# A change to a kernel

A Trainium2 kernel in raw Bass. Each change is traced through the code before it is run; then its result is given, and at the end why.

## The inputs

From the reference program:

~~~python
kernel_name = 'mk_adj_preln_d2_adj_r2_3a23d5'
_drawn_inputs = setup_inputs
def setup_inputs(seed: int=0):
    np.random.seed(seed)
    _w = jnp.asarray
    def _rec_inputs():
        import jax
        import jax.numpy as jnp
        _gk = jax.random.key(seed)
        x = -0.000929 + 1 * jax.random.normal(jax.random.fold_in(_gk, 1), (4096, 128), jnp.float32)
        _a = jax.random.bernoulli(jax.random.fold_in(_gk, 2), 0.00390625, (4096, 4096))
        _a = jnp.logical_or(_a, jnp.eye(4096, dtype=bool))
        _af = _a.astype(jnp.float32)
        adj = _af
        return (x, adj)
    x, adj = _rec_inputs()
    def _L0_gnn_setup():
        import jax, jax.numpy as jnp
        import numpy as np
        N, DIN, DOUT = (4096, 128, 128)
        NEG = -9000000000000000.0
        ALPHA = 0.2
        key = jax.random.key(seed)
        kx, ka, kw, ks, kr = jax.random.split(key, 5)
        X = jax.random.normal(kx, (N, DIN), dtype=jnp.float32)
        A = (jax.random.uniform(ka, (N, N)) < 0.01).astype(jnp.float32)
        A = A.at[jnp.arange(N), jnp.arange(N)].set(1.0)
        lim_w = float(np.sqrt(6.0 / (DIN + DOUT)))
        W = jax.random.uniform(kw, (DOUT, DIN), jnp.float32, -lim_w, lim_w)
        b = jnp.zeros((DOUT,), jnp.float32)
        lim_a = float(np.sqrt(6.0 / (DOUT + 1)))
        a_s = jax.random.uniform(ks, (DOUT, 1), jnp.float32, -lim_a, lim_a)
        a_r = jax.random.uniform(kr, (DOUT, 1), jnp.float32, -lim_a, lim_a)
        return {'X': X, 'A': A, 'W': W, 'b': b, 'a_s': a_s, 'a_r': a_r}
    _L0_gnn_all = _L0_gnn_setup()
    _L0_gnn_in = {k: v for k, v in _L0_gnn_all.items() if k in ('W', 'b', 'a_s', 'a_r')}
    del _L0_gnn_all
    def _L1_gnn_setup():
        import jax, jax.numpy as jnp
        import numpy as np
        N, D = (4096, 128)
        EDGE_PROB = 0.005
        COS_EPS = 1e-08
        key = jax.random.key(seed)
        kx, ka = jax.random.split(key)
        x = jax.random.normal(kx, (N, D), dtype=jnp.float32)
        adj = (jax.random.uniform(ka, (N, N)) < EDGE_PROB).astype(jnp.float32)
        return {'t': jnp.float32(0.0), 'x': x, 'adj': adj, 'alpha': jnp.float32(0.5), 'beta': jnp.float32(1.0)}
    _L1_gnn_all = _L1_gnn_setup()
    _L1_gnn_in = {k: v for k, v in _L1_gnn_all.items() if k in ('t', 'alpha', 'beta')}
    del _L1_gnn_all
    return {'x': x, 'adj': adj, 'L0_gnn_W': _L0_gnn_in['W'], 'L0_gnn_b': _L0_gnn_in['b'], 'L0_gnn_a_s': _L0_gnn_in['a_s'], 'L0_gnn_a_r': _L0_gnn_in['a_r'], 'L1_gnn_t': _L1_gnn_in['t'], 'L1_gnn_alpha': _L1_gnn_in['alpha'], 'L1_gnn_beta': _L1_gnn_in['beta']}
def setup_inputs(seed=0):
    import zlib
    import numpy as np
    out = dict(_drawn_inputs(seed))
    spreads = {'L0_gnn_b': (0.0, 0.1)}
    factors = {}
    for name, (base, spread) in spreads.items():
        noise = np.random.default_rng([zlib.crc32(name.encode()), seed]).standard_normal(out[name].shape)
        drawn = base * np.exp(spread * noise) if base else spread * noise
        out[name] = jnp.asarray(drawn.astype(out[name].dtype))
    for name, factor in factors.items():
        out[name] = (out[name] * factor).astype(out[name].dtype)
    return out
~~~

## The kernel

This version passes the check below. Parts that the changes do not touch are left out, as marked.

~~~python
from contextlib import ExitStack
import concourse.bass as bass
from concourse import mybir
ALU = mybir.AluOpType
ACT = mybir.ActivationFunctionType
F32 = mybir.dt.float32
F16 = mybir.dt.float16
BF16 = mybir.dt.bfloat16
U8 = mybir.dt.uint8
U16 = mybir.dt.uint16
AX = mybir.AxisListType
P = 128
SLOPE = 0.2
LN_EPS = 1e-5
COS_EPS = 1e-8
HN_SCALE = 256.0
DH_SCALE = 1024.0
H_SCALE = 64.0
EDGE = 4.0
Y_SCALE = 16.0
def gat_then_cosine_diffusion(nc, x, adjT, WT, params, out):
    N, D = x.shape
    T = N // P
    CW = 1024
    C = N // CW
    R = CW // P
    HW = CW // 2
    RH = R // 2
    A = D + 1
    BK = 3
    NT = C * T
    SLOTS = 4
    ASLOTS = 4
    TP = T // 2
    assert D == P and N == C * CW
    assert T * EDGE < 256
    def bank(r):
        return r // BK, (r % BK) * A
    BANKS = [(k, min(BK, R - BK * k)) for k in range((R + BK - 1) // BK)]
    def wait(engine, semaphore, value):
        if not (isinstance(value, int) and value <= 0):
            engine.wait_ge(semaphore, value)
    with ExitStack() as ctx:
        def sb(name, shape, dt=F32):
            return ctx.enter_context(nc.sbuf_tensor(name, shape, dt))
        def sem(name):
            return ctx.enter_context(nc.semaphore(name))
# ... lines 48 to 51 left out
        res = sb("res", [P, T, D])
# ... lines 53 to 76 left out
        def col(k):
            return sc[:, k:k + 1]
        def row(ap, t):
            return ap[:, bass.ds(t, 1), :].squeeze(1)
        def flat(ap):
            return ap.rearrange("p a b -> p (a b)")
        SHIFT = 16
        cb = cbuf[:, SHIFT:SHIFT + N]
# ... lines 85 to 104 left out
        tot = degb[:, :].bitcast(F32)[:, 0:A]
        a16 = flat(wt[:, :, :]).bitcast(BF16).rearrange("p (s i) -> p s i", s=2 * ASLOTS)
        hparts = wt[:, 1, :].bitcast(F16).rearrange("p (k t d) -> p k t d", k=2, d=D)
        ps = ctx.enter_context(nc.psum_tensor("ps", [P, 8, 512], F32))
        def area(k):
            return flat(ps[:, 2 * k:2 * k + 2, :])
        def first_bank(c):
            return 4 * (c % 2)
        def acc(fb, r, width):
            b, o = bank(r)
            return ps[:, fb + b, o:o + width]
        def accs(fb, k, n):
            return ps[:, fb + k, 0:n * A].rearrange("p (r a) -> p r a", a=A)
        def buffers(c):
            return 3 if c < C - 1 else 2
        def weights(n, c):
            b = n % buffers(c)
            return wt3 if b == 2 else wt[:, b, :]
        x_loaded = [sem(f"x_loaded{q}") for q in range(C)]
        w_loaded = sem("w_loaded")
# ... lines 125 to 153 left out
        deg_psum = sem("deg_psum")
        acc_free = sem("acc_free")
        h1_ready = sem("h1_ready")
        ssq_ready = sem("ssq_ready")
        dh_hi = sem("dh_hi")
        dh_lo = sem("dh_lo")
        a16_dve = sem("a16_dve")
        a16_act = sem("a16_act")
        a16_used = sem("a16_used")
        d_free = [sem(f"d_free{k}") for k in range(2)]
        d_step = sem("d_step")
        hn_ready = sem("hn_ready")
        hnT_psum = sem("hnT_psum")
        hnT_hi = sem("hnT_hi")
        hnT_lo = sem("hnT_lo")
        hp_hi = sem("hp_hi")
        hp_ready = sem("hp_ready")
        tot_psum = sem("tot_psum")
        z_ready = sem("z_ready")
        q_ready = sem("q_ready")
        y_ready = sem("y_ready")
        yhi_ready = sem("yhi_ready")
        ylo_ready = sem("ylo_ready")
        y_used = sem("y_used")
        sums_ready = sem("sums_ready")
        sums_kept = sem("sums_kept")
        out_ready = sem("out_ready")
        stored = sem("stored")
        xt = x.rearrange("(t p) d -> p t d", p=P)
        ot = out.rearrange("(t p) d -> p t d", p=P)
        at = adjT.rearrange("(t p) (c i) -> c t p i", p=P, i=CW)
        POW_LN0 = [q + 1 for q in range(C)]
        def POW_DIS(c):
            return C + 2 * c + 1
        def POW_LN1(c):
            return C + 2 * c + 2
        POW_NORM = (3 * C + 1, 3 * C + 2)
        FIRST_GROUPS = [(hf, 2 * q + g) for q in range(T // (2 * ASLOTS)) for hf in range(2) for g in range(2)]
        FIRST_DONE = [ASLOTS * (1 + max(k for k, (h, _) in enumerate(FIRST_GROUPS) if h == hf)) for hf in range(2)]
        LAST_TWO = len(FIRST_GROUPS) - 2
        FIRST_SET = [k % 2 if k < LAST_TWO else 0 for k in range(LAST_TWO + 2)]
        SLOT_BEFORE = [k - 2 if k <= LAST_TWO else k - 1 for k in range(LAST_TWO + 2)]
        def a16_slot(c, hf, g, s, place):
            if place is None:
                return s, (2 * c + hf) * T + g * ASLOTS + s - (ASLOTS - 1)
            return FIRST_SET[place] * ASLOTS + s, SLOT_BEFORE[place] * ASLOTS + s + 1
        G_PARTS = [(0, 2), (2, R)] + [(q * R, (q + 1) * R) for q in range(1, C)]
        block = ctx.enter_context(nc.Block())
        @block.sync
        def _(sp):
            sp.dma_start(par_sb, params).then_inc(w_loaded, 16)
            sp.dma_start(wtr[:, 0:D], WT).then_inc(w_loaded, 16)
            for q in range(C):
                sp.dma_start(res[:, q * R:(q + 1) * R, :], xt[:, q * R:(q + 1) * R, :]).then_inc(x_loaded[q], 16)
            def load(c, g, first):
                for s in range(SLOTS):
                    if not first:
                        sp.wait_ge(adj_kept, c * T + g * SLOTS + s - (SLOTS - 1))
                    sp.dma_start(stage[:, s, :], at[c, g * SLOTS + s]).then_inc(stage_loaded[s], 16)
            load(0, 0, True)
            with sp.Fori(1, T // SLOTS) as g:
                load(0, g, False)
            with sp.Fori(1, C) as c:
                with sp.Fori(0, T // SLOTS) as g:
                    load(c, g, False)
            pieces = [(c * R, (c + 1) * R) for c in range(C - 1)] + [(T - R, T - RH), (T - RH, T)]
            for k, (t0, t1) in enumerate(pieces):
                sp.wait_ge(out_ready, k + 1)
                sp.dma_start(ot[:, t0:t1, :], res[:, t0:t1, :]).then_inc(stored, 16)
            sp.wait_ge(stored, 16 * len(pieces))
        @block.gpsimd
        def _(pool):
            pool.memset(ident[:, :], 0.0).then_inc(consts_ready, 1)
            pool.memset(half[:, :], -0.5).then_inc(consts_ready, 1)
            pool.memset(ones[:, :], 1.0).then_inc(consts_ready, 1)
            pool.memset(ones16[:, :], 1.0).then_inc(consts_ready, 1)
            pool.memset(onesb[:, :], 1.0).then_inc(consts_ready, 1)
            pool.memset(hcol[:, :], H_SCALE).then_inc(consts_ready, 1)
            pool.wait_ge(consts_ready, 6)
            pool.affine_select(out=ident[:, :], in_=ident[:, :], compare_op=ALU.not_equal, fill=1.0, base=0,
                               pattern=[[-1, P]], channel_multiplier=1).then_inc(consts_ready, 1)
            chunk_cols = [slice(q * R, (q + 1) * R) for q in range(C)]
            asks = [(rstd, 0, w) for w in chunk_cols]
            for w in chunk_cols:
                asks += [(dis, 1, w), (rstd, 0, w)]
# ... lines 239 to 243 left out
        def _(act):
            def normalize(dst, t):
                return nc.scalar.activation(dst, res[:, t, :], ACT.Relu, bias=nmr[:, t:t + 1], scale=rstd[:, t:t + 1])
            act.wait_ge(wprod_ready, 1)
            nc.scalar.activation(wtr[:, D:A], ps[:, 7, 128:129], ACT.Copy).then_inc(wprod_kept, 1)
# ... lines 249 to 252 left out
            def keep(g):
                for s in range(SLOTS):
                    act.wait_ge(stage_loaded[s], 16 * g + 16)
                    nc.scalar.activation(adj8[:, g * SLOTS + s, :], stage[:, s, :], ACT.Copy,
                                         scale=EDGE).then_inc(adj_kept, 1)
# ... lines 258 to 268 left out
            def c_exp(q):
                act.wait_ge(s_psum, q + 1)
                nc.scalar.activation(cb[:, q * CW:(q + 1) * CW], area(0 if q == 0 else 2), ACT.Exp, bias=col(C_MBS),
                                     scale=-(1 - SLOPE)).then_inc(c_raw, 1)
            GC = T // SLOTS
# ... lines 274 to 277 left out
            for q in range(1, C):
                with act.Fori((2, 3, 6)[q - 1], (3, 6, 9)[q - 1]) as g:
                    keep(g)
                c_exp(q)
            def norm1(c, rows=range(R)):
                act.wait_ge(nmr_ready, 2 + c)
                for r in rows:
                    ins = normalize(h1[:, c * R + r, :], c * R + r)
                if R - 1 in rows:
                    ins.then_inc(h1_ready, 1)
            AHEAD = 5
            with act.Fori(9, GC + AHEAD) as g:
                keep(g)
            act.wait_ge(g_ready, len(G_PARTS))
            for c in range(C - 1):
                norm1(c)
                with act.Fori((c + 1) * GC + AHEAD, min((c + 2) * GC + AHEAD, C * GC)) as g:
                    keep(g)
            def dis_h(q, rows=range(R)):
                act.wait_ge(pow_done, POW_DIS(q))
                for r in rows:
                    t = q * R + r
                    ins = nc.scalar.activation(dh[:, t, 0, :], h1[:, t, :], ACT.Copy, scale=dis[:, t:t + 1])
                if R - 1 in rows:
                    ins.then_inc(dh_hi, 1)
            def squares(q):
                act.wait_ge(h1_ready, q + 1)
                if q >= 1:
                    act.wait_ge(ssq_ready, q)
                for t in range(R):
                    ins = nc.scalar.activation(area(1 + q // (C - 1))[:, t * D:(t + 1) * D], h1[:, q * R + t, :], ACT.Square,
                                               accum_out=ssq[:, q * R + t:q * R + t + 1])
                ins.then_inc(ssq_ready, 1)
            act.wait_ge(adj_kept, NT)
            for q in range(C - 1):
                dis_h(q)
            act.wait_ge(acc_free, C - 1)
            for q in range(C - 1):
                squares(q)
            def widen(c, hf, g, place=None):
                for s in range(ASLOTS // 2, ASLOTS):
                    slot, used = a16_slot(c, hf, g, s, place)
                    wait(act, a16_used, used)
                    nc.scalar.activation(a16[:, slot, :], adj8[:, c * T + g * ASLOTS + s, hf * HW:(hf + 1) * HW],
                                         ACT.Copy).then_inc(a16_act, 1)
            def make_hn(c, hf):
                for t in range(RH):
                    tile = c * R + hf * RH + t
                    ins = nc.scalar.activation(hn[:, t, :], row(h1, tile), ACT.Copy, scale=invn[:, bass.ds(tile, 1)])
                ins.then_inc(hn_ready, 1)
            def hnT_high(sub, hf):
                act.wait_ge(hnT_psum, sub)
                w = bass.ds((sub - 1) * HW, HW)
                nc.scalar.activation(hnT[:, 0, w], ps[:, 4 + hf, :], ACT.Copy).then_inc(hnT_hi, 1)
            def high_hp(c):
                nc.scalar.activation(hparts[:, 0, :, :], h1[:, bass.ds(c * R, R), :], ACT.Copy,
                                     scale=H_SCALE).then_inc(hp_hi, 1)
            def beside_diffusion(c, hf):
                widen(c, hf, 0)
                hnT_high(2 * c + hf, 1 - hf)
                for g in range(1, GC):
                    widen(c, hf, g)
                    if g == 3:
                        make_hn(c, hf)
                    if g == 4 and hf == 1:
                        high_hp(c)
            for place, (hf, g) in enumerate(FIRST_GROUPS):
                if place < 2:
                    act.wait_ge(p_used, NT - 1 + place)
                if place == 6:
                    norm1(C - 1, range(R // 2))
                if place == 7:
                    norm1(C - 1, range(R // 2, R))
                if place == 8:
                    act.wait_ge(h1_ready, C)
                    dis_h(C - 1, range(R // 2))
                if place == 9:
                    dis_h(C - 1, range(R // 2, R))
                if place == 10:
                    squares(C - 1)
                if place == 11:
                    act.wait_ge(pow_done, POW_NORM[0])
                    act.wait_ge(degb_ready, C)
                    make_hn(0, 0)
                if place == 15:
                    hnT_high(1, 0)
                    make_hn(0, 1)
                widen(0, hf, g, place)
            act.wait_ge(a16_used, LAST_TWO * ASLOTS)
            high_hp(0)
            act.wait_ge(pow_done, POW_NORM[1])
            with act.Fori(1, C) as c:
                beside_diffusion(c, 0)
                beside_diffusion(c, 1)
            hnT_high(2 * C, 1)
            def expo(n, par):
                act.wait_ge(z_ready, n + 1)
                nc.scalar.activation(area(par), area(par), ACT.Exp, bias=col(C_NB),
                                     scale=col(C_BSC)).then_inc(q_ready, 1)
            def y_high(n, par):
                act.wait_ge(y_ready, n + 1)
                wait(act, y_used, n - 1)
                nc.scalar.activation(yp[:, par, 0, :], wt[:, par, :], ACT.Copy,
                                     scale=Y_SCALE).then_inc(yhi_ready, 1)
            act.wait_ge(a16_used, 2 * NT)
            expo(0, 0)
            expo(1, 1)
            y_high(0, 0)
            expo(2, 0)
            y_high(1, 1)
            def keep_sums(c):
                wait(act, out_ready, c)
                for k, n in BANKS:
                    if k < len(BANKS) - 1:
                        act.wait_ge(sums_ready, c * (len(BANKS) - 1) + k + 1)
                    else:
                        act.wait_ge(y_used, (c + 1) * T)
                    nc.scalar.activation(fin[:, k * BK:k * BK + n, :], accs(4, k, n), ACT.Copy).then_inc(sums_kept, 1)
            for c in range(C):
                if c >= 1:
                    expo(c * T + 1, 1)
                    y_high(c * T, 0)
                    expo(c * T + 2, 0)
                    keep_sums(c - 1)
                    y_high(c * T + 1, 1)
                with act.Fori(c * TP + 1, (c + 1) * TP - (c == C - 1)) as k:
                    expo(2 * k + 1, 1)
                    y_high(2 * k, 0)
                    expo(2 * k + 2, 0)
                    y_high(2 * k + 1, 1)
            expo(NT - 1, 1)
            y_high(NT - 2, 0)
            y_high(NT - 1, 1)
        @block.tensor
        def _(pe):
# ... lines 413 to 417 left out
            def keep_clock(n):
                for _ in range(n):
                    pe.matmul(ps[:, 6, 0:P], ones16[:, :], ones16[:, :], start=True, stop=True)
            def turn_h0(q):
                pe.wait_ge(h0_ready[q], 1)
                if q >= 2:
                    pe.wait_ge(h0T_ready, q - 1)
                for t in range(R):
                    mm = pe.transpose(area(q % 2)[:, t * P:(t + 1) * P], h0[:, q * R + t, :], ident[:, :])
                mm.then_inc(h0T_psum, 1)
            def project(q):
                pe.wait_ge(h0T_ready, q + 1)
                if q == 0:
                    pe.wait_ge(wprod_kept, 4)
                if q >= 1:
                    pe.wait_ge(H_kept, q)
                for t in range(R):
                    mm = pe.matmul(acc(4, t, A), h0T[:, (q * R + t) * P:(q * R + t + 1) * P], wtr,
                                   start=True, stop=True)
                mm.then_inc(H_psum, 1)
            def scores(q):
                for f in range(CW // 512):
                    mm = pe.matmul(ps[:, (0 if q == 0 else 4) + f, :], ws_sb,
                                   h0T[:, q * CW + f * 512:q * CW + (f + 1) * 512], start=True, stop=True)
                mm.then_inc(s_psum, 1)
# ... lines 443 to 458 left out
            def attend(c, k, k0=0):
                fb = first_bank(c)
                for t in (2 * k, 2 * k + 1):
                    n = c * T + t
                    pe.wait_ge(p_ready, 2 * k0 + n + 1)
                    for r in range(R):
                        mm = pe.matmul(acc(fb, r, A), weights(n, c)[:, r * P:(r + 1) * P], row(gbuf, 2 * k0 + t),
                                       start=t == 0 and isinstance(k0, int) and r % BK == 0, stop=False,
                                       skip_group_check=True)
                    mm.then_inc(p_used, 1)
            def attend_three(c, k, k0=0):
                for m in range(k, k + 3):
                    attend(c, m, k0)
            def degrees(c):
                pe.wait_ge(degb_ready, c + 1)
                for r in range(R):
                    mm = pe.matmul(ps[:, first_bank(c) + 3, r:r + 1], degb[:, r * P:(r + 1) * P], onesb[:, 0:1],
                                   start=r == 0, stop=r == R - 1, skip_group_check=True)
                mm.then_inc(deg_psum, 1)
            for c in range(C):
                if c == 0:
                    pe.wait_ge(g_ready, 1)
                    attend(0, 0)
                    scores(1)
                    pe.wait_ge(g_ready, 2)
                    for k in range(1, 4):
                        attend(0, k)
                    for q in range(2, C):
                        pe.wait_ge(g_ready, q + 1)
                        attend_three(0, 4 + 3 * (q - 2))
                        pe.wait_ge(c_raw, q)
                        scores(q)
                    pe.wait_ge(g_ready, len(G_PARTS))
                    done = 4 + 3 * (C - 2)
                else:
                    if c == 1:
                        pe.wait_ge(c_raw, C)
                    else:
                        pe.wait_ge(acc_free, c - 1)
                    for k in range(4):
                        attend(c, k)
                        if k == 1:
                            degrees(c - 1)
                    done = 4
                with pe.Fori(0, (TP - done) // 3) as kk:
                    attend_three(c, done, 3 * kk)
            degrees(C - 1)
            def diffuse(c, hf, t, place=None):
                s = t % ASLOTS
                if place is None:
                    slot, before = s, (2 * c + hf) * (T // 2) + (t - s) // 2
                else:
                    slot, before = FIRST_SET[place] * ASLOTS + s, place * (ASLOTS // 2)
                pe.wait_ge(a16_dve if s < ASLOTS // 2 else a16_act, before + s % (ASLOTS // 2) + 1)
                if t % R == 0:
                    pe.wait_ge(dh_lo, t // R + 1)
                for r in range(RH):
                    mm = pe.matmul(ps[:, 2 * hf + r // 2, (r % 2) * 2 * D:(r % 2 + 1) * 2 * D],
                                   a16[:, slot, r * P:(r + 1) * P], dh[:, t, :, :].rearrange("p k d -> p (k d)"),
                                   start=t == 0 and r % 2 == 0, stop=t == T - 1, skip_group_check=True)
                mm.then_inc(a16_used, 1)
            def turn_hn(c, hf):
                pe.wait_ge(hn_ready, 2 * c + hf + 1)
                for t in range(RH):
                    mm = pe.transpose(ps[:, 4 + hf, t * P:(t + 1) * P], hn[:, t, :], ident[:, :])
                mm.then_inc(hnT_psum, 1)
            def diffuse_half(c, hf):
                pe.wait_ge(d_free[hf], c)
                for t in range(T - ASLOTS):
                    diffuse(c, hf, t)
                turn_hn(c, hf)
                for t in range(T - ASLOTS, T):
                    diffuse(c, hf, t)
            pe.wait_ge(acc_free, C - 1)
            pe.wait_ge(ssq_ready, C - 1)
            for k, (hf, g) in enumerate(FIRST_GROUPS):
                for s in range(ASLOTS):
                    diffuse(0, hf, g * ASLOTS + s, k)
                if g == T // ASLOTS - 1:
                    turn_hn(0, hf)
            with pe.Fori(1, C) as c:
                diffuse_half(c, 0)
                diffuse_half(c, 1)
            def cosine(c, t, n, par):
                wait(pe, y_ready, n - 1)
                if isinstance(n, int) and n < 2:
                    pe.wait_ge(d_free[par], C)
                for a, b in ((0, 0), (0, 1), (1, 0)):
                    for f in range(CW // 512):
                        mm = pe.matmul(ps[:, 2 * par + f, :], hnT[:, a, bass.ds(t * P, P)],
                                       hnT[:, b, bass.ds(c * CW + f * 512, 512)],
                                       start=(a, b) == (0, 0), stop=a == 1, skip_group_check=True)
                mm.then_inc(z_ready, 1)
            def weigh(t, n, par, c=None):
                first, last = c is not None and t == 0, c is not None and t == T - 1
                pe.wait_ge(ylo_ready, n + 1)
                for r in range(R):
                    if first and r % BK == 0:
                        wait(pe, sums_kept, ((c - 1) * len(BANKS) + r // BK + 1) if c >= 1 else 0)
                    hi, lo = (yp[:, par, k, r * P:(r + 1) * P] for k in range(2))
                    pe.matmul(acc(4, r, A), hi, hp[:, t, 0:A], start=first and r % BK == 0, stop=False,
                              skip_group_check=True)
                    pe.matmul(acc(4, r, D), hi, hp[:, t, A:A + D], start=False, stop=False, skip_group_check=True)
                    mm = pe.matmul(acc(4, r, A), lo, hp[:, t, 0:A], start=False, stop=False, skip_group_check=True)
                    if last and r % BK == BK - 1:
                        mm.then_inc(sums_ready, 1)
                mm.then_inc(y_used, 1)
# ... lines 566 to 575 left out
            AHEAD = 3
            for c in range(C):
                for t in range(4):
                    n = c * T + t
                    cosine(c, t + AHEAD, n + AHEAD, (t + AHEAD) % 2)
                    weigh(t, n, t % 2, c)
                with pe.Fori(1, T // 4 - 1) as g:
                    for s in range(4):
                        cosine(c, 4 * g + s + AHEAD, c * T + 4 * g + s + AHEAD, (s + AHEAD) % 2)
# ... lines 585 to 593 left out
        def _(dve):
            class Chain:
                def __init__(self, semaphore, base=0):
                    self.semaphore, self.base, self.k = semaphore, base, 0
                def link(self, ins):
                    self.k += 1
                    ins.then_inc(self.semaphore, 1)
                    dve.wait_ge(self.semaphore, self.base + self.k)
            pro = Chain(dve_step)
            def row_stats(c, rows):
                for t in rows:
                    ins = nc.vector.bn_stats(bst[:, t, :], res[:, c * R + t, :])
                pro.link(ins)
            def ask_rstd(c, m=0):
                for t in range(R):
                    ins = nc.vector.bn_aggr(mv[:, m, t, :], bst[:, t, :])
                pro.link(ins)
                nc.vector.tensor_scalar(pow_in[:, 0, c * R:(c + 1) * R], mv[:, m, :, 1], LN_EPS, None,
                                        ALU.add).then_inc(pow_asked, 1)
            def statistics(c, m=0):
                row_stats(c, range(R))
                ask_rstd(c, m)
            def mean_shift(c, answer, m=0):
                dve.wait_ge(pow_done, answer)
                w = slice(c * R, (c + 1) * R)
                nc.vector.scalar_tensor_tensor(out=nmr[:, w], in0=mv[:, m, :, 0], scalar=-1.0, in1=rstd[:, w],
                                               op0=ALU.mult, op1=ALU.mult).then_inc(nmr_ready, 1)
            def center(q, m):
                w = slice(q * R, (q + 1) * R)
                pro.link(nc.vector.tensor_tensor(h0[:, w, :], res[:, w, :],
                                                 mv[:, m, :, 0:1].broadcast_to([P, R, D]), ALU.subtract))
            def norm0(q):
                dve.wait_ge(pow_done, POW_LN0[q])
                w = slice(q * R, (q + 1) * R)
                nc.vector.scalar_tensor_tensor(
                    out=h0[:, w, :], in0=h0[:, w, :], scalar=0.0, in1=rstd[:, w].unsqueeze(2).broadcast_to([P, R, D]),
                    op0=ALU.max, op1=ALU.mult).then_inc(h0_ready[q], 1)
            def keep_H(q):
                dve.wait_ge(H_psum, q + 1)
                for k, n in BANKS:
                    t0 = q * R + k * BK
                    ins = nc.vector.tensor_tensor(gbuf[:, t0:t0 + n, :], accs(4, k, n),
                                                  brow.unsqueeze(1).broadcast_to([P, n, A]), ALU.add)
                ins.then_inc(H_kept, 1)
# ... lines 638 to 654 left out
            dve.wait_ge(scal_ready, 1)
            pro.link(nc.vector.tensor_scalar(col(C_T), col(C_EMA), 1.0, None, ALU.add))
            pro.link(nc.vector.reciprocal(col(C_SIG), col(C_T)))
            nc.vector.tensor_scalar(col(C_MSIG), col(C_SIG), -1.0, -1.0, ALU.mult, ALU.add)
            nc.vector.tensor_scalar(col(C_BSC), beta, 1.0 / HN_SCALE ** 2, None, ALU.mult)
            nc.vector.scalar_tensor_tensor(out=col(C_NB), in0=beta, scalar=-1.0, in1=beta, op0=ALU.mult, op1=ALU.min)
            pro.link(nc.vector.tensor_scalar(col(C_AS), col(C_BAS), -(1 - SLOPE), None, ALU.mult))
            for q in range(1, C - 1):
                keep_H(q)
            dve.wait_ge(H_psum, C)
            for k, n in BANKS:
                t0 = (C - 1) * R + k * BK
                ins = nc.vector.tensor_tensor(gbuf[:, t0:t0 + n, D], accs(4, k, n)[:, :, D],
                                              brow[:, D:A].broadcast_to([P, n]), ALU.add)
            pro.link(ins)
            nc.vector.tensor_reduce(col(C_RMAX), gbuf[:, :, D], AX.X, ALU.max).then_inc(rmax_part, 1)
            def keep_last(k, n):
                t0 = (C - 1) * R + k * BK
                return nc.vector.tensor_tensor(gbuf[:, t0:t0 + n, 0:D], accs(4, k, n)[:, :, 0:D],
                                               brow[:, 0:D].unsqueeze(1).broadcast_to([P, n, D]), ALU.add)
            keep_last(*BANKS[0])
# ... lines 676 to 680 left out
            nc.vector.tensor_scalar(col(C_M2R), ps[:, 7, 400:401], -SLOPE, None, ALU.mult)
            pro.link(nc.vector.tensor_scalar(col(C_M8R), ps[:, 7, 400:401], -(1 - SLOPE), None, ALU.mult))
            nc.vector.tensor_tensor(col(C_MBS), col(C_AS), col(C_M8R), ALU.add).then_inc(shift_ready, 1)
            keep_last(*BANKS[2]).then_inc(H_kept, 1)
            def scale_H(part):
                t0, t1 = G_PARTS[part]
                nc.vector.tensor_tensor(gbuf[:, t0:t1, 0:D], gbuf[:, t0:t1, 0:D],
                                        gj[:, t0:t1].unsqueeze(2).broadcast_to([P, t1 - t0, D]), ALU.mult)
                nc.vector.tensor_copy(gbuf[:, t0:t1, D], gj[:, t0:t1]).then_inc(g_ready, 1)
            def cap_c(q):
                dve.wait_ge(c_raw, q + 1)
                w = slice(q * CW, (q + 1) * CW)
                nc.vector.tensor_scalar(cb[:, w], cb[:, w], 1.0, None, ALU.min).then_inc(c_ready, 1)
            def edge_weights(c, t, t0=0):
                n = c * T + t
                dve.wait_ge(adj_kept, t0 + n + 1)
                wait(dve, p_used, t0 + n + 1 - buffers(c))
                nc.vector.scalar_tensor_tensor(out=weights(n, c), in0=cb[:, c * CW:(c + 1) * CW],
                                               scalar=vj[:, bass.ds(t0 + t, 1)], in1=row(adj8, t0 + n),
                                               op0=ALU.max, op1=ALU.mult).then_inc(p_ready, 1)
            def count_edges(c, k, k0=0):
                m = k0 + c * TP + k
                if isinstance(k0, int) and k == 0:
                    return
                if isinstance(k0, int) and k == 1:
                    wait(dve, degb_ready, c)
                    before = adj_pairs[:, 2 * m - 2:2 * m, :]
                else:
                    dve.wait_ge(count_step, m - 1)
                    before = degs[:, :, :]
                nc.vector.tensor_tensor(degs[:, :, :], before, adj_pairs[:, bass.ds(2 * m, 2), :],
                                        ALU.add).then_inc(count_step, 1)
            def sum_counts(c):
                dve.wait_ge(count_step, (c + 1) * TP - 1)
                wait(dve, deg_psum, c)
                even, odd = (degs[:, k, :].bitcast(U8) for k in range(2))
                nc.vector.tensor_tensor(degb[:, :], even, odd, ALU.add).then_inc(degb_ready, 1)
                dve.sem_inc(count_step, 1)
            def edge_pair(c, k, k0=0):
                edge_weights(c, 2 * k, 2 * k0)
                edge_weights(c, 2 * k + 1, 2 * k0)
                count_edges(c, k, k0)
            def edge_pairs(c, done, until=TP):
                with dve.Fori(0, (until - done) // 3) as kk:
                    for k in range(done, done + 3):
                        edge_pair(c, k, 3 * kk)
            def ask_dis(c):
                dve.wait_ge(deg_psum, c + 1)
                nc.vector.tensor_scalar(pow_in[:, 1, c * R:(c + 1) * R], ps[:, first_bank(c) + 3, 0:R], EDGE,
                                        1.0 / (EDGE * DH_SCALE ** 2), ALU.max, ALU.mult).then_inc(pow_asked, 1)
            def invert_den(c):
                dve.wait_ge(p_used, (c + 1) * T)
                for k, n in BANKS:
                    ins = nc.vector.reciprocal(rden[:, k * BK:k * BK + n], accs(first_bank(c), k, n)[:, :, D])
                pro.link(ins)
            def add_attention(c, rows):
                for r in rows:
                    dst = res[:, c * R + r, :]
                    ins = nc.vector.scalar_tensor_tensor(out=dst, in0=acc(first_bank(c), r, D), scalar=rden[:, r:r + 1],
                                                         in1=dst, op0=ALU.mult, op1=ALU.add)
                if R - 1 in rows:
                    ins.then_inc(acc_free, 1)
            def dis_h_low(q, rows=range(R)):
                dve.wait_ge(dh_hi, q + 1)
                for t in rows:
                    t += q * R
                    ins = nc.vector.scalar_tensor_tensor(out=dh[:, t, 1, :], in0=h1[:, t, :], scalar=dis[:, t:t + 1],
                                                         in1=dh[:, t, 0, :], op0=ALU.mult, op1=ALU.subtract)
                if R - 1 in rows:
                    ins.then_inc(dh_lo, 1)
            low, high = range(R // 2), range(R // 2, R)
            cap_c(0)
            dve.wait_ge(c_ready, 1)
# ... lines 754 to 756 left out
            edge_weights(0, 1)
            scale_H(1)
            edge_pair(0, 1)
            edge_pair(0, 2)
            edge_pair(0, 3)
            for k in range(4, 13, 3):
                scale_H(2 + (k - 4) // 3)
                edge_pairs(0, k, k + 3)
            edge_pairs(0, 13)
            cap_c(1)
            for c in range(1, C):
                dve.wait_ge(c_ready, c + 1)
                edge_weights(c, 0)
                sum_counts(c - 1)
                edge_weights(c, 1)
                edge_pair(c, 1)
                invert_den(c - 1)
                add_attention(c - 1, low)
                edge_pair(c, 2)
                add_attention(c - 1, high)
                edge_pair(c, 3)
                ask_dis(c - 1)
                dve.wait_ge(acc_free, c)
                row_stats(c - 1, low)
                edge_pair(c, 4)
                row_stats(c - 1, high)
                edge_pair(c, 5)
                ask_rstd(c - 1)
                edge_pair(c, 6)
                mean_shift(c - 1, POW_LN1(c - 1))
                if c + 1 < C:
                    cap_c(c + 1)
                    edge_pairs(c, 7)
            edge_pairs(C - 1, 7, 13)
            edge_pair(C - 1, 13)
            dis_h_low(0, low)
            edge_pair(C - 1, 14)
            dis_h_low(0, high)
            edge_pair(C - 1, 15)
            dis_h_low(1)
            def widen(c, hf, g, place=None):
                for s in range(ASLOTS // 2):
                    slot, used = a16_slot(c, hf, g, s, place)
                    wait(dve, a16_used, used)
                    nc.vector.tensor_copy(a16[:, slot, :],
                                          adj8[:, c * T + g * ASLOTS + s, hf * HW:(hf + 1) * HW]).then_inc(a16_dve, 1)
            def take_diffusion(chain, c, hf, part):
                dve.wait_ge(a16_used, FIRST_DONE[hf] if isinstance(c, int) and c == 0 else (2 * c + hf + 1) * T)
                for r in range(RH):
                    tile = c * R + hf * RH + r
                    o = (r % 2) * 2 * D + part * D
                    ins = nc.vector.scalar_tensor_tensor(
                        out=row(res, tile), in0=ps[:, 2 * hf + r // 2, o:o + D], scalar=disd[:, bass.ds(tile, 1)],
                        in1=row(res, tile), op0=ALU.mult, op1=ALU.add)
                if part:
                    chain.link(ins)
                else:
                    ins.then_inc(d_free[hf], 1)
            def hnT_low(sub, hf):
                dve.wait_ge(hnT_hi, sub)
                w = bass.ds((sub - 1) * HW, HW)
                nc.vector.tensor_tensor(hnT[:, 1, w], ps[:, 4 + hf, :], hnT[:, 0, w], ALU.subtract).then_inc(hnT_lo, 1)
            def drop_h1(chain, c):
                w = bass.ds(c * R, R)
                chain.link(nc.vector.scalar_tensor_tensor(out=res[:, w, :], in0=h1[:, w, :], scalar=col(C_MSIG),
                                                          in1=res[:, w, :], op0=ALU.mult, op1=ALU.add))
            def split_h1(chain, c):
                w = bass.ds(c * R, R)
                dve.wait_ge(hp_hi, c + 1)
                chain.link(nc.vector.scalar_tensor_tensor(out=hparts[:, 1, :, :], in0=h1[:, w, :], scalar=H_SCALE,
                                                          in1=hparts[:, 0, :, :], op0=ALU.mult, op1=ALU.subtract))
            def place_hp(c):
                w = bass.ds(c * R, R)
                nc.vector.tensor_copy(hp[:, w, D], hcol[:, :])
                nc.vector.tensor_copy(hp[:, w, 0:D], hparts[:, 0, :, :])
                nc.vector.tensor_copy(hp[:, w, A:A + D], hparts[:, 1, :, :]).then_inc(hp_ready, 1)
            def beside_diffusion(chain, c, hf):
                sub = 2 * c + hf
                for g in range(T // ASLOTS):
                    widen(c, hf, g)
                    if g == 1:
                        hnT_low(sub, 1 - hf)
                    if g == 2:
                        take_diffusion(chain, c - 1 + hf, 1 - hf, 1)
                    if g == 3:
                        take_diffusion(chain, c - 1 + hf, 1 - hf, 0)
                    if g == 4 and hf == 0:
                        drop_h1(chain, c)
                    if g == 5 and hf == 1:
                        split_h1(chain, c)
                    if g == 6 and hf == 1:
                        place_hp(c)
            def ask_norms(which, w):
                dve.wait_ge(ssq_ready, C - 1 + which)
                nc.vector.tensor_scalar(pow_in[:, 2, w], ssq[:, w], COS_EPS ** 2, 1.0 / HN_SCALE ** 2,
                                        ALU.max, ALU.mult).then_inc(pow_asked, 1)
            for place, (hf, g) in enumerate(FIRST_GROUPS):
                if place < 2:
                    dve.wait_ge(p_used, NT - 1 + place)
                if place == 15:
                    hnT_low(1, 0)
                    take_diffusion(pro, 0, 0, 1)
                widen(0, hf, g, place)
                if place == 0:
                    sum_counts(C - 1)
                if place == 1:
                    invert_den(C - 1)
                    add_attention(C - 1, low)
                if place == 2:
                    ask_dis(C - 1)
                    add_attention(C - 1, high)
                if place == 3:
                    dve.wait_ge(acc_free, C)
                    row_stats(C - 1, range(R))
                if place == 4:
                    ask_rstd(C - 1)
                    ask_norms(0, slice(0, T - R))
                if place == 5:
                    dis_h_low(2, low)
                    mean_shift(C - 1, POW_LN1(C - 1))
                if place == 6:
                    dis_h_low(2, high)
                if place == 7:
                    pro.link(nc.vector.tensor_scalar(disd[:, :], dis[:, :], 1.0 / (EDGE * DH_SCALE ** 2), None,
                                                     ALU.mult))
                    drop_h1(pro, 0)
                if place == 9:
                    dis_h_low(C - 1)
                if place == 11:
                    ask_norms(1, slice(T - R, T))
            take_diffusion(pro, 0, 0, 0)
            split_h1(pro, 0)
            place_hp(0)
            with dve.Fori(1, C) as c:
                chain = Chain(d_step, (c - 1) * 4)
                beside_diffusion(chain, c, 0)
                beside_diffusion(chain, c, 1)
            hnT_low(2 * C, 1)
            take_diffusion(pro, C - 1, 1, 1)
            take_diffusion(pro, C - 1, 1, 0)
            def mask(n, par):
                dve.wait_ge(q_ready, n + 1)
                wait(dve, ylo_ready, n - 1)
                nc.vector.scalar_tensor_tensor(out=wt[:, par, :], in0=area(par), scalar=col(C_E0),
                                               in1=adj8[:, n, :], op0=ALU.subtract, op1=ALU.mult).then_inc(y_ready, 1)
            def y_low(n, par):
                dve.wait_ge(yhi_ready, n + 1)
                nc.vector.scalar_tensor_tensor(out=yp[:, par, 1, :], in0=wt[:, par, :], scalar=Y_SCALE,
                                               in1=yp[:, par, 0, :], op0=ALU.mult,
                                               op1=ALU.subtract).then_inc(ylo_ready, 1)
            def take_sums(c):
                dve.wait_ge(out_ready, c)
                for k, n in BANKS:
                    if k < len(BANKS) - 1:
                        dve.wait_ge(sums_ready, c * (len(BANKS) - 1) + k + 1)
                    else:
                        dve.wait_ge(y_used, (c + 1) * T)
                    ins = nc.vector.tensor_tensor(fin[:, k * BK:k * BK + n, :], accs(4, k, n),
                                                  tot[:, :].unsqueeze(1).broadcast_to([P, n, A]), ALU.add)
                pro.link(ins)
            def add_tot(c, rows):
                dve.wait_ge(sums_kept, (c + 1) * len(BANKS))
                w = slice(rows[0], rows[-1] + 1)
                pro.link(nc.vector.tensor_tensor(fin[:, w, :], fin[:, w, :],
                                                 tot[:, :].unsqueeze(1).broadcast_to([P, len(rows), A]), ALU.add))
            def invert_sums():
                pro.link(nc.vector.reciprocal(rden[:, :], fin[:, :, D]))
                pro.link(nc.vector.tensor_scalar(rden[:, :], rden[:, :], col(C_SIG), None, ALU.mult))
            def finish(c, rows):
                for r in rows:
                    dst = res[:, c * R + r, :]
                    ins = nc.vector.scalar_tensor_tensor(out=dst, in0=fin[:, r, 0:D], scalar=rden[:, r:r + 1],
                                                         in1=dst, op0=ALU.mult, op1=ALU.add)
                if R - 1 in rows or c == C - 1:
                    ins.then_inc(out_ready, 1)
            def mask_pair(k):
                mask(2 * k + 1, 1)
                y_low(2 * k, 0)
                mask(2 * k + 2, 0)
                y_low(2 * k + 1, 1)
# ... lines 937 to 944 left out
            for c in range(C):
                done = 2
                if c >= 1:
                    mask_pair(c * TP)
                    mask_pair(c * TP + 1)
                    add_tot(c - 1, low)
                    mask_pair(c * TP + 2)
                    add_tot(c - 1, high)
                    mask_pair(c * TP + 3)
                    invert_sums()
                    done = 4
                    for r in range(0, R, 2):
                        mask_pair(c * TP + done)
                        finish(c - 1, range(r, r + 2))
                        done += 1
                with dve.Fori(c * TP + done, (c + 1) * TP - (c == C - 1)) as k:
                    mask_pair(k)
            mask(NT - 1, 1)
# ... lines 963 to 965 left out
            invert_sums()
            finish(C - 1, low)
            finish(C - 1, high)
def kernel(**inputs):
    import numpy as _np
    import concourse.bacc as _bacc
    from concourse import mybir as _mybir
    from concourse.bass_utils import run_bass_kernel_spmd as _run
    x = _np.ascontiguousarray(inputs["x"])
    n = x.shape[1]
    b = _np.asarray(inputs["L0_gnn_b"])
    W = _np.asarray(inputs["L0_gnn_W"])
# ... lines 978 to 986 left out
    args = [nc.dram_tensor(k, v.shape, _mybir.dt.from_np(v.dtype), kind="ExternalInput").ap()
            for k, v in arrays.items()]
    args.append(nc.dram_tensor("out", x.shape, _mybir.dt.from_np(x.dtype), kind="ExternalOutput").ap())
    gat_then_cosine_diffusion(nc, *args)
    r = _run(nc, [arrays], core_ids=[0])
    return r.results[0]["out"]
~~~

## The check

Each version is built for the chip and then run in the instruction-level simulator with its race detector on. The run must end, and the outputs must be finite and agree with the reference within bounds. A version can fail by a data race, a semaphore race, a deadlock, NaN or inf, wrong values, a read of memory that it has not written, or a refusal by the build. The simulator fills memory that was never written with NaN and refuses most reads of bytes that still belong to an earlier tile.

## Change 1, to the kernel above

~~~diff
--- before.py
+++ after.py
@@ -190,13 +190,12 @@
         POW_NORM = (3 * C + 1, 3 * C + 2)
         FIRST_GROUPS = [(hf, 2 * q + g) for q in range(T // (2 * ASLOTS)) for hf in range(2) for g in range(2)]
         FIRST_DONE = [ASLOTS * (1 + max(k for k, (h, _) in enumerate(FIRST_GROUPS) if h == hf)) for hf in range(2)]
-        LAST_TWO = len(FIRST_GROUPS) - 2
-        FIRST_SET = [k % 2 if k < LAST_TWO else 0 for k in range(LAST_TWO + 2)]
-        SLOT_BEFORE = [k - 2 if k <= LAST_TWO else k - 1 for k in range(LAST_TWO + 2)]
+        def last(c):
+            return isinstance(c, int) and c == C - 1
         def a16_slot(c, hf, g, s, place):
             if place is None:
                 return s, (2 * c + hf) * T + g * ASLOTS + s - (ASLOTS - 1)
-            return FIRST_SET[place] * ASLOTS + s, SLOT_BEFORE[place] * ASLOTS + s + 1
+            return (place % 2) * ASLOTS + s, (place - 2) * ASLOTS + s + 1
         G_PARTS = [(0, 2), (2, R)] + [(q * R, (q + 1) * R) for q in range(1, C)]
         block = ctx.enter_context(nc.Block())
         @block.sync
@@ -339,7 +338,9 @@
                     widen(c, hf, g)
                     if g == 3:
                         make_hn(c, hf)
-                    if g == 4 and hf == 1:
+                    if g == 4 and hf == 0:
+                        high_hp(c - 1)
+                    if g == 4 and hf == 1 and last(c):
                         high_hp(c)
             for place, (hf, g) in enumerate(FIRST_GROUPS):
                 if place < 2:
@@ -359,16 +360,15 @@
                     act.wait_ge(pow_done, POW_NORM[0])
                     act.wait_ge(degb_ready, C)
                     make_hn(0, 0)
-                if place == 15:
-                    hnT_high(1, 0)
-                    make_hn(0, 1)
                 widen(0, hf, g, place)
-            act.wait_ge(a16_used, LAST_TWO * ASLOTS)
-            high_hp(0)
+            hnT_high(1, 0)
+            make_hn(0, 1)
             act.wait_ge(pow_done, POW_NORM[1])
-            with act.Fori(1, C) as c:
+            with act.Fori(1, C - 1) as c:
                 beside_diffusion(c, 0)
                 beside_diffusion(c, 1)
+            beside_diffusion(C - 1, 0)
+            beside_diffusion(C - 1, 1)
             hnT_high(2 * C, 1)
             def expo(n, par):
                 act.wait_ge(z_ready, n + 1)
@@ -508,7 +508,7 @@
                 if place is None:
                     slot, before = s, (2 * c + hf) * (T // 2) + (t - s) // 2
                 else:
-                    slot, before = FIRST_SET[place] * ASLOTS + s, place * (ASLOTS // 2)
+                    slot, before = (place % 2) * ASLOTS + s, place * (ASLOTS // 2)
                 pe.wait_ge(a16_dve if s < ASLOTS // 2 else a16_act, before + s % (ASLOTS // 2) + 1)
                 if t % R == 0:
                     pe.wait_ge(dh_lo, t // R + 1)
@@ -793,7 +793,7 @@
             edge_pair(C - 1, 14)
             dis_h_low(0, high)
             edge_pair(C - 1, 15)
-            dis_h_low(1)
+            dis_h_low(1, low)
             def widen(c, hf, g, place=None):
                 for s in range(ASLOTS // 2):
                     slot, used = a16_slot(c, hf, g, s, place)
@@ -840,12 +840,12 @@
                         take_diffusion(chain, c - 1 + hf, 1 - hf, 1)
                     if g == 3:
                         take_diffusion(chain, c - 1 + hf, 1 - hf, 0)
-                    if g == 4 and hf == 0:
+                    if g == 4 and hf == 1:
                         drop_h1(chain, c)
-                    if g == 5 and hf == 1:
-                        split_h1(chain, c)
-                    if g == 6 and hf == 1:
-                        place_hp(c)
+                    if g == 5 and (hf == 0 or last(c)):
+                        split_h1(chain, c if hf else c - 1)
+                    if g == 6 and (hf == 0 or last(c)):
+                        place_hp(c if hf else c - 1)
             def ask_norms(which, w):
                 dve.wait_ge(ssq_ready, C - 1 + which)
                 nc.vector.tensor_scalar(pow_in[:, 2, w], ssq[:, w], COS_EPS ** 2, 1.0 / HN_SCALE ** 2,
@@ -853,12 +853,10 @@
             for place, (hf, g) in enumerate(FIRST_GROUPS):
                 if place < 2:
                     dve.wait_ge(p_used, NT - 1 + place)
-                if place == 15:
-                    hnT_low(1, 0)
-                    take_diffusion(pro, 0, 0, 1)
                 widen(0, hf, g, place)
                 if place == 0:
                     sum_counts(C - 1)
+                    dis_h_low(1, high)
                 if place == 1:
                     invert_den(C - 1)
                     add_attention(C - 1, low)
@@ -884,13 +882,15 @@
                     dis_h_low(C - 1)
                 if place == 11:
                     ask_norms(1, slice(T - R, T))
+            hnT_low(1, 0)
+            take_diffusion(pro, 0, 0, 1)
             take_diffusion(pro, 0, 0, 0)
-            split_h1(pro, 0)
-            place_hp(0)
-            with dve.Fori(1, C) as c:
+            with dve.Fori(1, C - 1) as c:
                 chain = Chain(d_step, (c - 1) * 4)
                 beside_diffusion(chain, c, 0)
                 beside_diffusion(chain, c, 1)
+            beside_diffusion(pro, C - 1, 0)
+            beside_diffusion(pro, C - 1, 1)
             hnT_low(2 * C, 1)
             take_diffusion(pro, C - 1, 1, 1)
             take_diffusion(pro, C - 1, 1, 0)
~~~

### Trace

1. The diff, hunk by hunk.
   - Setup: `FIRST_SET`, `SLOT_BEFORE` and `LAST_TWO` go. `last(c)` is added, and `a16_slot` uses `place % 2` and `(place - 2) * ASLOTS + s + 1`.
   - ACT `beside_diffusion`: `high_hp(c - 1)` at hf 0, g 4, and `high_hp(c)` at hf 1 only for the last c. Touches `hparts`, `hp_hi`.
   - ACT first groups: `hnT_high(1, 0)` and `make_hn(0, 1)` move behind place 15, `high_hp(0)` and its wait go, and the last c is peeled.
   - PE `diffuse`: slot from `place % 2`.
   - DVE before the groups: `dis_h_low(1, low)`, with `high` moved to place 0.
   - DVE `beside_diffusion`: `drop_h1` moves from hf 0, g 4 to hf 1, g 4. Split and place move to hf 0 for c-1, plus hf 1 for the last c.
   - DVE first groups: `hnT_low(1, 0)` and `take_diffusion(pro, 0, 0, 1)` move behind place 15, `split_h1(pro, 0)` and `place_hp(0)` go, and the last c is peeled onto `pro`.

2. Constants: T=32, C=4, R=8, RH=4, HW=512, NT=128, TP=16. `FIRST_GROUPS` has 16 entries. Place 12 is (0,6), 13 is (0,7), 14 is (1,6), 15 is (1,7), and `FIRST_DONE` is [56, 64].

3. Slots in the first groups. Places 0 and 1 ask for counts of at most 0 and skip the wait. Place 2, s=0 asks for 1, which is place 0's diffusion of slot 0. Place 14, s=3 asks for 52, place 12's last. Place 15, s=0 asks for 53, place 13's first on slot 4. PE picks the same slot, and `before = place * 2` matches two increments per place on each of `a16_dve` and `a16_act`. Counts and slots agree.

4. Entry to the loop. `widen(1, 0, 0)` asks for 64+s-3, so 61 to 64, and writes slots 0..3. Their last readers are now place 14, counts 57 to 60, so the wait is stricter than needed. Place 15 already has all its data by then, so PE reaches 64. No cycle.

5. Does `high_hp(0)` overwrite slots still being read? `hparts` is `wt[:, 1, :]`, which is a16 slots 4..7. Place 15 now reads them until count 64. `high_hp(0)` comes at c=1, hf 0, after `widen(1, 0, 4)`, whose ACT s=3 waited for 64+16+3-3 = 80. `split_h1` on DVE comes later still, at g 5, and waits for `hp_hi`. Loop groups only use slots 0..3. Closed by the `a16_used` wait.

6. `hp_hi` counts. ACT emits h(0) at c=1, h(1) at c=2, h(2) at c=3 hf 0, and h(3) at c=3 hf 1. DVE `split_h1(k)` waits k+1 in the same order. `high_hp(3)` overwrites the halves that `place_hp(2)` reads at hf 0, g 6. ACT at hf 1, g 4 has waited for 7*32+16 = 240, whose diffusions need hf 1 widenings that DVE queues after `place_hp(2)`. Closed.

7. Chain counts. In the loop the links are take (hf 0), split (hf 0), take (hf 1), drop (hf 1): four, matching base `(c - 1) * 4` for c=1, 2. The peeled body runs on `pro`, whose Python counter continues. No value is off.

8. Moved turns. PE `turn_hn(0, 1)` needs `hn_ready` 2, given by `make_hn(0, 1)` after `hnT_high(1, 0)`, which needs `hnT_psum` 1 from after place 13. No cycle. Bank 4 is rewritten by `turn_hn(1, 0)` only after PE's `d_free[0] >= 1`, which DVE increments after `hnT_low(1, 0)`. Closed.

9. `dis_h_low(1, high)` at place 0: PE first needs `dh_lo >= 2` at place 4, t=8. DVE queues it ahead of widening place 1, and `dh_hi` 2 was posted by ACT before its groups. Increments remain in order. Closed.

10. The moved `drop_h1`. It reads and writes `res[:, w, :]`, tiles 8c..8c+7. In hf 1 of the same c, g 2 runs `take_diffusion(chain, c, 0, 1)`, linked, and g 3 runs `take_diffusion(chain, c, 0, 0)`, which writes tiles 8c..8c+3. Part 0 takes the branch `ins.then_inc(d_free[hf], 1)`, with no DVE wait. Formerly the linked drop preceded both parts. Does any wait now stand between part 0 and the drop?

11. For c=1, hf 1: after part 0 come `widen(1, 1, 4)` s=0 and s=1, waiting for `a16_used` 96+16-3 = 109 and 110. Those counts are diffusions t=12 and t=13 of group 3, whose DVE tiles were posted by `widen(1, 1, 3)`, issued before part 0. So both waits can be met while part 0 is still in flight. The widen copies' own increments are observed by PE only for t=16 and t=17, counts 113 and 114, which DVE has not waited for when it reaches the drop.

12. Can PE carry `d_free[0]` back? Part 0 of (1, 0) makes it 2. PE waits for 2 only at `diffuse_half(2, 0)`, beyond hf 1. `chain.link` in the drop waits after the drop itself, not before. The only earlier link is part 1's, issued before part 0. Nothing orders part 0's writes with the drop's read and write of tiles 8..11. The same holds at c=2 (tiles 16..19) and in the peeled c=3 (24..27), where on PE `d_free[0]` 4 is awaited only by `cosine`.

13. Is one engine's queue enough? The Trainium skill's VectorE page says the DRAIN does not make a same-engine read-after-write safe. It also reports that one intervening DVE op removed the stale read on silicon, and two copies stand between here. So chip values could well be right, but that is a measurement, not a semaphore order. The kernel puts a wait on such same-engine reads even across other work: `dve.wait_ge(acc_free, c)` before `row_stats`, `act.wait_ge(h1_ready, C)` before `dis_h`. The race detector is on, and this pair lacks one.

14. Remaining: tiles 8c+4..8c+7 in the drop are touched by `take_diffusion(c, 1)` only after the drop's link. `take_diffusion(pro, 0, 0, 1)` is linked before its part 0, and chunk 0's drop at place 7 still precedes both. Buffers declared in lines left out could alias `hp`, but its writes move later only.

15. Weighing: counts, slots and the `hparts` reuse hold, and no deadlock appears. The fault met first is the unordered DVE pair on `res` at c=1, hf 1: part 0 of `take_diffusion` against `drop_h1`, present on every iteration. The forecast is a data race report. The remaining doubt is whether the detector accepts the queue with two copies between.

Verdict before the run: it fails with a data race (chance of passing: 9 in 100).

### Result

The version failed with a data race.

~~~text
RaceCondition: Single-core race (core 0)
READ(res) without proper synchronization with prior op WRITE(res) which is DVE instruction #547, but this READ is only synchronized with DVE instructions through #546.
Prior Instruction I-7009 : DVE TensorScalarPtr wait:S[a16_used]>=R[DVE_tmp_6888] out=[dt.float32@res_set:R[DVE_tmp_6947][[4096, 128], [1, 128]]] in=[dt.float32@ps_set:[[4096, 128], [1, 128]], dt.float32@disd_set:R[DVE_tmp_6952][[32, 128], [1, 1]], dt.float32@res_set:R[DVE_tmp_6947][[4096, 128], [1, 128]]] op0=AluOpType.mult reverse0=False op1=AluOpType.add reverse1=False apply_transpose=False is_tensor_scalar_addr=False is_scalar_tensor_tensor=True is_tensor_tensor_scan=False negate_second_output=False 
Current Instruction I-7025 : DVE TensorScalarPtr out=[dt.float32@res_set:R[DVE_tmp_6947][[4096, 128], [1, 1024]]] in=[dt.float32@cbuf_set:R[DVE_tmp_7030][[4128, 128], [1, 1024]], dt.float32@sc_set+8:[[16, 128], [1, 1]], dt.float32@res_set:R[DVE_tmp_6947][[4096, 128], [1, 1024]]] op0=AluOpType.mult reverse0=False op1=AluOpType.add reverse1=False apply_transpose=False is_tensor_scalar_addr=False is_scalar_tensor_tensor=True is_tensor_tensor_scan=False negate_second_output=False  update:S[d_step]++1
~~~

## Trying a fix

Steps 10 to 12 found it: WRITE(res), I-7009 or DVE #547, is part 0; unsynchronized I-7025 is `drop_h1`, covered through #546. The drop must run behind linked part 1 and link before part 0; `g == 2` supplies both without another wait.

~~~diff
--- before.py
+++ after.py
@@ -841,5 +841,5 @@
                     if g == 3:
                         take_diffusion(chain, c - 1 + hf, 1 - hf, 0)
-                    if g == 4 and hf == 1:
+                    if g == 2 and hf == 1:
                         drop_h1(chain, c)
                     if g == 5 and (hf == 0 or last(c)):
~~~

At hf 1, g 2 part 1 links, `drop_h1` reads and writes `res` and links, and part 0 starts only at g 3. The order of links stays take, split, take, drop, so the base of four per iteration holds. `drop_h1` still precedes `place_hp(c)`. The remaining risk is a fault hidden by this race, likely in storage shared by `hp` and `h1` or in the lines left out. Chance of passing: 88 in 100.

The patched version passed the check.

The pass confirms that the race on `res` is gone and that no other fault showed in the simulator; the patched version was not run on a chip. The patch cures the fault for the check, by real order: the drop keeps its half but loses two groups of distance. "must run behind linked part 1 and link before part 0" is too strict: at `g == 4`, a DVE wait for `d_free[0]` >= c+1 before the drop would also do.

## Why change 1 failed

The deciding rule is that a VectorE read of what an earlier VectorE instruction wrote needs a wait or an explicit drain that covers the write. Before change 1 the drop ran at `hf == 0`, ahead of both parts, and `chain.link` waited for it. The Trainium skill's VectorE page says DRAIN alone is no fence, yet one intervening DVE op removed the stale read in its measurement; two copies intervene here, so a chip is likely unharmed (not run).

On a chip. Only the checker objects to this; by the code and the pages no harm to the result on a chip follows (not run).

The trace in hindsight. The forecast was right, and by the real cause. Steps 10 to 12 decided it. Recounted: 53, 80, 240, 109, 110, 113 and `FIRST_DONE` [56, 64] all hold. Step 15's doubt whether the detector accepts the queue with two copies between is settled: it does not. The patched version keeps the slot, `hparts` and peeling changes, and the simulator reported no fault in them. No second fault was named. Step 14 touched left-out buffer declarations without resting the verdict on them.

To carry over. When an in-place update is moved behind another update of the same tiles on VectorE, find the semaphore that the later one waits for and recount which earlier instruction it reaches. An increment meant for another engine, such as `d_free`, orders nothing on VectorE unless it is awaited there or comes back through another engine before that point.
